# Moving two tables from one-hot lookup to gathers, widening the id-spread buffering, and reordering the per-block schedule of a DLRM interaction tower

A Trainium2 kernel in raw Bass, reviewed for correctness before it was run.

## The reference

~~~python
import numpy as np
import jax
import jax.numpy as jnp
def _softmax(x, axis=-1):
    return jax.nn.softmax(x, axis=axis)
def _gelu(x):
    return jax.nn.gelu(x, approximate=True)
def _silu(x):
    return jax.nn.silu(x)
def _sigmoid(x):
    return jax.nn.sigmoid(x)
def _layernorm(x, axis=-1, eps=1e-05):
    m = jnp.mean(x, axis=axis, keepdims=True)
    v = jnp.var(x, axis=axis, keepdims=True)
    return (x - m) / jnp.sqrt(v + eps)
def _scatter_add(tgt, idx, src, axis=0):
    return tgt.at[idx].add(src)
def _segment_sum(src, seg, n):
    return jax.ops.segment_sum(src, seg, n)
kernel_name = 'mk_dlrm_tower_d1_rec_r8_de96ea'
def setup_inputs(seed: int=0):
    np.random.seed(seed)
    _w = jnp.asarray
    def _rec_inputs():
        import jax
        import jax.numpy as jnp
        _tk = jax.random.key(seed)
        ids = jnp.stack([jax.random.randint(jax.random.fold_in(_tk, 200 + f), (512,), 0, v, jnp.int32) for f, v in enumerate([1000, 125000, 1250, 1250, 1250, 1250, 1000, 1250, 1250, 1250, 12500, 1000, 12500, 1250, 1000, 1250, 1000, 12500, 1000, 1250, 1000, 12500, 12500, 1250, 1000, 12500])], axis=1)
        tbl_0 = 0.05 * jax.random.normal(jax.random.fold_in(_tk, 500 + 0), (1000, 128), jnp.float32)
        tbl_1 = 0.05 * jax.random.normal(jax.random.fold_in(_tk, 500 + 1), (125000, 128), jnp.float32)
        tbl_2 = 0.05 * jax.random.normal(jax.random.fold_in(_tk, 500 + 2), (1250, 128), jnp.float32)
        tbl_3 = 0.05 * jax.random.normal(jax.random.fold_in(_tk, 500 + 3), (1250, 128), jnp.float32)
        tbl_4 = 0.05 * jax.random.normal(jax.random.fold_in(_tk, 500 + 4), (1250, 128), jnp.float32)
        tbl_5 = 0.05 * jax.random.normal(jax.random.fold_in(_tk, 500 + 5), (1250, 128), jnp.float32)
        tbl_6 = 0.05 * jax.random.normal(jax.random.fold_in(_tk, 500 + 6), (1000, 128), jnp.float32)
        tbl_7 = 0.05 * jax.random.normal(jax.random.fold_in(_tk, 500 + 7), (1250, 128), jnp.float32)
        tbl_8 = 0.05 * jax.random.normal(jax.random.fold_in(_tk, 500 + 8), (1250, 128), jnp.float32)
        tbl_9 = 0.05 * jax.random.normal(jax.random.fold_in(_tk, 500 + 9), (1250, 128), jnp.float32)
        tbl_10 = 0.05 * jax.random.normal(jax.random.fold_in(_tk, 500 + 10), (12500, 128), jnp.float32)
        tbl_11 = 0.05 * jax.random.normal(jax.random.fold_in(_tk, 500 + 11), (1000, 128), jnp.float32)
        tbl_12 = 0.05 * jax.random.normal(jax.random.fold_in(_tk, 500 + 12), (12500, 128), jnp.float32)
        tbl_13 = 0.05 * jax.random.normal(jax.random.fold_in(_tk, 500 + 13), (1250, 128), jnp.float32)
        tbl_14 = 0.05 * jax.random.normal(jax.random.fold_in(_tk, 500 + 14), (1000, 128), jnp.float32)
        tbl_15 = 0.05 * jax.random.normal(jax.random.fold_in(_tk, 500 + 15), (1250, 128), jnp.float32)
        tbl_16 = 0.05 * jax.random.normal(jax.random.fold_in(_tk, 500 + 16), (1000, 128), jnp.float32)
        tbl_17 = 0.05 * jax.random.normal(jax.random.fold_in(_tk, 500 + 17), (12500, 128), jnp.float32)
        tbl_18 = 0.05 * jax.random.normal(jax.random.fold_in(_tk, 500 + 18), (1000, 128), jnp.float32)
        tbl_19 = 0.05 * jax.random.normal(jax.random.fold_in(_tk, 500 + 19), (1250, 128), jnp.float32)
        tbl_20 = 0.05 * jax.random.normal(jax.random.fold_in(_tk, 500 + 20), (1000, 128), jnp.float32)
        tbl_21 = 0.05 * jax.random.normal(jax.random.fold_in(_tk, 500 + 21), (12500, 128), jnp.float32)
        tbl_22 = 0.05 * jax.random.normal(jax.random.fold_in(_tk, 500 + 22), (12500, 128), jnp.float32)
        tbl_23 = 0.05 * jax.random.normal(jax.random.fold_in(_tk, 500 + 23), (1250, 128), jnp.float32)
        tbl_24 = 0.05 * jax.random.normal(jax.random.fold_in(_tk, 500 + 24), (1000, 128), jnp.float32)
        tbl_25 = 0.05 * jax.random.normal(jax.random.fold_in(_tk, 500 + 25), (12500, 128), jnp.float32)
        _rk = jax.random.fold_in(_tk, 7)
        r_bottom_output = -0.000520686 + 1.00062 * jax.random.normal(jax.random.fold_in(_rk, 101), (512, 128), jnp.float32)
        W_top1 = 0.0456912 * jax.random.normal(jax.random.fold_in(_tk, 801), (479, 512), jnp.float32)
        W_top2 = 0.0441942 * jax.random.normal(jax.random.fold_in(_tk, 802), (512, 256), jnp.float32)
        W_top3 = 0.0625 * jax.random.normal(jax.random.fold_in(_tk, 803), (256, 1), jnp.float32)
        b_top1 = jnp.zeros((512,), jnp.float32)
        b_top2 = jnp.zeros((256,), jnp.float32)
        return (r_bottom_output, ids, tbl_0, tbl_1, tbl_2, tbl_3, tbl_4, tbl_5, tbl_6, tbl_7, tbl_8, tbl_9, tbl_10, tbl_11, tbl_12, tbl_13, tbl_14, tbl_15, tbl_16, tbl_17, tbl_18, tbl_19, tbl_20, tbl_21, tbl_22, tbl_23, tbl_24, tbl_25, W_top1, b_top1, W_top2, b_top2, W_top3)
    r_bottom_output, ids, tbl_0, tbl_1, tbl_2, tbl_3, tbl_4, tbl_5, tbl_6, tbl_7, tbl_8, tbl_9, tbl_10, tbl_11, tbl_12, tbl_13, tbl_14, tbl_15, tbl_16, tbl_17, tbl_18, tbl_19, tbl_20, tbl_21, tbl_22, tbl_23, tbl_24, tbl_25, W_top1, b_top1, W_top2, b_top2, W_top3 = _rec_inputs()
    def _L0_rec_setup():
        import jax, jax.numpy as jnp
        import numpy as np
        NUM_FEATURES = 27
        _TRIU_I, _TRIU_J = np.triu_indices(NUM_FEATURES, k=1)
        key = jax.random.key(seed)
        k1, k2 = jax.random.split(key)
        bottom_output = jax.random.normal(k1, (2048, 128), dtype=jnp.float32)
        embeddings = jax.random.normal(k2, (2048, 26, 128), dtype=jnp.float32)
        return {'bottom_output': bottom_output, 'embeddings': embeddings}
    _L0_rec_all = _L0_rec_setup()
    _L0_rec_in = {k: v for k, v in _L0_rec_all.items() if k in ()}
    del _L0_rec_all
    return {'r_bottom_output': r_bottom_output, 'ids': ids, 'tbl_0': tbl_0, 'tbl_1': tbl_1, 'tbl_2': tbl_2, 'tbl_3': tbl_3, 'tbl_4': tbl_4, 'tbl_5': tbl_5, 'tbl_6': tbl_6, 'tbl_7': tbl_7, 'tbl_8': tbl_8, 'tbl_9': tbl_9, 'tbl_10': tbl_10, 'tbl_11': tbl_11, 'tbl_12': tbl_12, 'tbl_13': tbl_13, 'tbl_14': tbl_14, 'tbl_15': tbl_15, 'tbl_16': tbl_16, 'tbl_17': tbl_17, 'tbl_18': tbl_18, 'tbl_19': tbl_19, 'tbl_20': tbl_20, 'tbl_21': tbl_21, 'tbl_22': tbl_22, 'tbl_23': tbl_23, 'tbl_24': tbl_24, 'tbl_25': tbl_25, 'W_top1': W_top1, 'b_top1': b_top1, 'W_top2': W_top2, 'b_top2': b_top2, 'W_top3': W_top3}
def reference(r_bottom_output, ids, tbl_0, tbl_1, tbl_2, tbl_3, tbl_4, tbl_5, tbl_6, tbl_7, tbl_8, tbl_9, tbl_10, tbl_11, tbl_12, tbl_13, tbl_14, tbl_15, tbl_16, tbl_17, tbl_18, tbl_19, tbl_20, tbl_21, tbl_22, tbl_23, tbl_24, tbl_25, W_top1, b_top1, W_top2, b_top2, W_top3):
    import jax
    import jax.numpy as jnp
    def _L0_rec_ref(bottom_output, embeddings):
        import jax, jax.numpy as jnp
        import numpy as np
        NUM_FEATURES = 27
        _TRIU_I, _TRIU_J = np.triu_indices(NUM_FEATURES, k=1)
        all_emb = jnp.concatenate([bottom_output[:, None, :], embeddings], axis=1)
        gram = jnp.einsum('bfd,bgd->bfg', all_emb, all_emb)
        return gram[:, _TRIU_I, _TRIU_J]
    e = jnp.stack([tbl_0[ids[:, 0]], tbl_1[ids[:, 1]], tbl_2[ids[:, 2]], tbl_3[ids[:, 3]], tbl_4[ids[:, 4]], tbl_5[ids[:, 5]], tbl_6[ids[:, 6]], tbl_7[ids[:, 7]], tbl_8[ids[:, 8]], tbl_9[ids[:, 9]], tbl_10[ids[:, 10]], tbl_11[ids[:, 11]], tbl_12[ids[:, 12]], tbl_13[ids[:, 13]], tbl_14[ids[:, 14]], tbl_15[ids[:, 15]], tbl_16[ids[:, 16]], tbl_17[ids[:, 17]], tbl_18[ids[:, 18]], tbl_19[ids[:, 19]], tbl_20[ids[:, 20]], tbl_21[ids[:, 21]], tbl_22[ids[:, 22]], tbl_23[ids[:, 23]], tbl_24[ids[:, 24]], tbl_25[ids[:, 25]]], axis=1)
    z = _L0_rec_ref(r_bottom_output, e)
    z = z.reshape(z.shape[0], -1)
    h = jnp.concatenate([z, r_bottom_output], axis=1)
    h = jnp.maximum(h @ W_top1 + b_top1, 0.0)
    h = jnp.maximum(h @ W_top2 + b_top2, 0.0)
    y = h @ W_top3
    return y
_drawn_inputs = setup_inputs
def setup_inputs(seed=0):
    import zlib
    import numpy as np
    out = dict(_drawn_inputs(seed))
    spreads = {'b_top1': (0.0, 0.1), 'b_top2': (0.0, 0.1)}
    factors = {}
    for name, (base, spread) in spreads.items():
        noise = np.random.default_rng([zlib.crc32(name.encode()), seed]).standard_normal(out[name].shape)
        drawn = base * np.exp(spread * noise) if base else spread * noise
        out[name] = jnp.asarray(drawn.astype(out[name].dtype))
    for name, factor in factors.items():
        out[name] = (out[name] * factor).astype(out[name].dtype)
    return out
~~~

## The kernel before

This version passed the check below.

~~~python
from contextlib import ExitStack
import concourse.bass as bass
from concourse import mybir
F32 = mybir.dt.float32
F32R = mybir.dt.float32r
I32 = mybir.dt.int32
ALU = mybir.AluOpType
ACT = mybir.ActivationFunctionType
ROWS = [1000, 125000, 1250, 1250, 1250, 1250, 1000, 1250, 1250, 1250, 12500, 1000, 12500,
        1250, 1000, 1250, 1000, 12500, 1000, 1250, 1000, 12500, 12500, 1250, 1000, 12500]
TABLES = len(ROWS)
P = 128
Q = 32
NQ = P // Q
BATCH = 512
BLOCKS = BATCH // P
D = 128
FEATS = TABLES + 1
ONEHOT = [f for f in range(TABLES) if ROWS[f] == min(ROWS)][:8]
GATHERED = [f for f in range(TABLES) if f not in ONEHOT]
VCH = 8
VROWS = min(ROWS) // VCH
ORDER = [0] + [1 + f for f in ONEHOT] + [1 + f for f in GATHERED]
DENSE = 1 + len(ONEHOT)
ACT_CODES = 1
TPT = 4
WIDE = len(GATHERED) % TPT
TILES = len(GATHERED) // TPT
SPAN = P // TPT // NQ
SPANS = Q // SPAN
GATHERS = WIDE + SPANS * TILES
PART = {"a": range(0, TILES // 2), "b": range(TILES // 2, TILES)}
KPAIR = (FEATS - 1) // 2
PAIRS = FEATS * KPAIR
KS = [(1, 6), (6, 10), (10, 14)]
ZCH = 3
ZROWS = PAIRS // ZCH
H1, H2 = 512, 256
N1, N2 = H1 // P, H2 // P
BANK = 512
GPB = SPAN // 2
def pair_rows():
    rows = []
    for k in range(1, KPAIR + 1):
        for f in range(FEATS):
            a, b = sorted((ORDER[f], ORDER[(f + k) % FEATS]))
            rows.append(a * FEATS - a * (a + 1) // 2 + b - a - 1)
    return rows
def build(nc, ids_gather, row_base, ids_onehot, bottom, table_rows, onehot_tables, w1_pairs, w1_bottom, b1,
          w2, b2, w3, out):
    with ExitStack() as ctx:
        def sb(name, shape, dt=F32):
            return ctx.enter_context(nc.sbuf_tensor(name, shape, dt))
        def psum(name, shape):
            return ctx.enter_context(nc.psum_tensor(name, shape, F32))
        def sem(name):
            return ctx.enter_context(nc.semaphore(name))
        NK = len(ONEHOT)
        ids_g = sb("ids_g", [P, BLOCKS * GATHERS], I32)
        base_sb = sb("base_sb", [P, BLOCKS * GATHERS], I32)
        rows_g = sb("rows_g", [P, BLOCKS * GATHERS], I32)
        ids_o = sb("ids_o", [NK, BATCH], I32)
        bottom_sb = sb("bottom_sb", [P, BLOCKS, D])
        w1p_sb = sb("w1p_sb", [ZROWS, ZCH, H1])
        w1b_sb = sb("w1b_sb", [P, H1])
        w2_sb = sb("w2_sb", [P, N1, H2])
        w3_sb = sb("w3_sb", [P, N2])
        b1_sb = sb("b1_sb", [P, N1])
        b2_sb = sb("b2_sb", [P, N2])
        ident = sb("ident", [P, P])
        first_ids = sb("first_ids", [VROWS, BATCH], I32)
        ids_r = sb("ids_r", [NK, BATCH], F32R)
        pick = sb("pick", [NK, NK, VROWS], F32R)
        ids_all = sb("ids_all", [VROWS, NK, BATCH])
        table = sb("table", [VROWS, NK, VCH, D])
        row_i = sb("row_i", [VROWS, VCH], I32)
        row_of = sb("row_of", [VROWS, VCH])
        minus_row = sb("minus_row", [VROWS, VCH])
        distance = sb("distance", [VROWS, BATCH])
        high = [sb(f"high{i}", [VROWS, VCH, D], F32R) for i in range(2)]
        low = [sb(f"low{i}", [VROWS, VCH, D], F32R) for i in range(2)]
        onehot = [sb(f"onehot{i}", [VROWS, VCH, BATCH], F32R) for i in range(2)]
        denseT = sb("denseT", [P, DENSE, BATCH])
        emb = sb("emb", [P, GATHERS, D])
        featT = sb("featT", [P, Q, NQ, Q])
        gram = sb("gram", [P, Q, FEATS])
        gramT = sb("gramT", [P, FEATS + KPAIR, Q])
        pairs = sb("pairs", [P, PAIRS])
        pairsT = sb("pairsT", [ZROWS, ZCH, P])
        h1T = sb("h1T", [P, N1, P])
        h2T = sb("h2T", [P, N2, P])
        y_sb = sb("y_sb", [1, BATCH])
        psT = {"a": psum("psTa", [P, 4, P]), "b": psum("psTb", [P, 4, P])}
        psG = [psum(f"psG{i}", [P, 2, BANK]) for i in range(2)]
        psZ = psum("psZ", [P, 4, P])
        psM = psum("psM", [P, 4, P])
        ids_in = sem("ids_in")
        first_ids_in = sem("first_ids_in")
        onehot_ids_in = sem("onehot_ids_in")
        ids_r_ready = sem("ids_r_ready")
        pick_ready = sem("pick_ready")
        spread_done = sem("spread_done")
        spread_out = sem("spread_out")
        bottom_in = sem("bottom_in")
        weights_in = sem("weights_in")
        table_in = [sem(f"table_in{k}") for k in range(NK)]
        rows_ready = sem("rows_ready")
        ident_zero = sem("ident_zero")
        ident_ready = sem("ident_ready")
        iota_done = sem("iota_done")
        row_of_ready = sem("row_of_ready")
        pad_ready = sem("pad_ready")
        high_ready = sem("high_ready")
        low_ready = sem("low_ready")
        onehot_dve = sem("onehot_dve")
        onehot_act = sem("onehot_act")
        distance_ready = sem("distance_ready")
        lookup_done = sem("lookup_done")
        lookup_out = sem("lookup_out")
        bottomT_done = sem("bottomT_done")
        bottomT_ready = sem("bottomT_ready")
        gathered = [sem(f"gathered{k}") for k in range(GATHERS)]
        transposed = {g: sem(f"transposed_{g}") for g in PART}
        feat_in = {g: sem(f"feat_in_{g}") for g in PART}
        wide_transposed = sem("wide_transposed")
        wide_in = sem("wide_in")
        dense_in = sem("dense_in")
        gram_done = sem("gram_done")
        gram_act = sem("gram_act")
        gram_dve = sem("gram_dve")
        gramT_ready = sem("gramT_ready")
        pairs_act = sem("pairs_act")
        pairs_dve = sem("pairs_dve")
        pairsT_done = sem("pairsT_done")
        pairsT_act = sem("pairsT_act")
        pairsT_dve = sem("pairsT_dve")
        h1_done = sem("h1_done")
        h1_act = sem("h1_act")
        h1_dve = sem("h1_dve")
        h2_done = sem("h2_done")
        h2_ready = sem("h2_ready")
        y_done = sem("y_done")
        y_ready = sem("y_ready")
        out_written = sem("out_written")
        WEIGHT_DMAS = 6
        def spread_psum(k):
            return (psZ, psM)[k % 2][0:VROWS].rearrange("p a b -> p (a b)")
        def gram_block(span, j):
            return psG[span % 2][Q * j:Q * (j + 1), :, 0:GPB * NQ * FEATS].rearrange(
                "p b (i s) -> p b i s", i=GPB)[:, :, :, j * FEATS:(j + 1) * FEATS]
        def gram_to(span, j):
            return gram[Q * j:Q * (j + 1), span * SPAN:(span + 1) * SPAN, :].rearrange(
                "p (b i) g -> p b i g", b=2)
        def feat_to(span, part):
            lo = DENSE + WIDE + TPT * PART[part].start
            hi = DENSE + WIDE + TPT * PART[part].stop
            return featT[:, span * SPAN:(span + 1) * SPAN, :, lo:hi].rearrange("p i j f -> p (i j) f")
        def feat_from(part):
            return psT[part][:, 0:len(PART[part]), :].rearrange("p q (f s) -> p s (q f)", f=TPT)
        def dense_from(t, span):
            return denseT[:, :, bass.ts(t, P)].rearrange("p f (j i) -> p i j f", j=NQ)[
                :, span * SPAN:(span + 1) * SPAN]
        def band(k0, k1):
            return bass.AP(gramT, k0 * Q, [[(FEATS + KPAIR) * Q, P], [Q, k1 - k0], [Q + 1, FEATS]])
        def pairs_to(k0, k1):
            return pairs[:, (k0 - 1) * FEATS:(k1 - 1) * FEATS].rearrange("p (k f) -> p k f", f=FEATS)
        block = ctx.enter_context(nc.Block())
        @block.sync
        def _(sp):
            sp.dma_start(ids_g[:], ids_gather).then_inc(ids_in, 16)
            sp.dma_start(base_sb[:], row_base).then_inc(ids_in, 16)
            sp.dma_start(first_ids[:], ids_onehot[0:1, :].to_broadcast([VROWS, BATCH])).then_inc(first_ids_in, 16)
            sp.dma_start(ids_o[:], ids_onehot).then_inc(onehot_ids_in, 16)
            for k in range(NK):
                if k >= 2:
                    sp.wait_ge(high_ready, k - 1)
                sp.dma_start(table[:, k], onehot_tables[k].rearrange("(p c) d -> p c d", c=VCH))\
                    .then_inc(table_in[k], 16)
                if k == 1:
                    sp.dma_start(bottom_sb[:], bottom.rearrange("(t p) d -> p t d", p=P)).then_inc(bottom_in, 16)
            sp.wait_ge(high_ready, NK)
            sp.dma_start(w1b_sb[:], w1_bottom).then_inc(weights_in, 16)
            sp.dma_start(w1p_sb[:], w1_pairs.rearrange("(c p) n -> p c n", c=ZCH)).then_inc(weights_in, 16)
            sp.dma_start(w2_sb[:], w2.rearrange("(c p) n -> p c n", c=N1)).then_inc(weights_in, 16)
            sp.dma_start(b1_sb[:], b1).then_inc(weights_in, 16)
            sp.dma_start(b2_sb[:], b2).then_inc(weights_in, 16)
            sp.dma_start(w3_sb[:], w3).then_inc(weights_in, 16)
            sp.wait_ge(y_ready, BLOCKS)
            sp.dma_start(out, y_sb[:]).then_inc(out_written, 16)
            sp.wait_ge(out_written, 16)
        @block.gpsimd
        def _(pool):
            nc.gpsimd.iota(row_i[:], pattern=[[1, VCH]], base=0, channel_multiplier=VCH).then_inc(iota_done, 1)
            nc.gpsimd.memset(ident[:], 0.0).then_inc(ident_zero, 1)
            pool.wait_ge(ident_zero, 1)
            nc.gpsimd.affine_select(out=ident[:], in_=ident[:], compare_op=ALU.not_equal, fill=1.0, base=0,
                                    pattern=[[-1, P]], channel_multiplier=1).then_inc(ident_ready, 1)
            pool.wait_ge(rows_ready, 1)
            def gather(t, k):
                if t > 0:
                    pool.wait_ge(gathered[k], 16 * t)
                col = t * GATHERS + k
                nc.gpsimd.indirect_dma_start(
                    out=emb[:, k, :], out_offset=None, in_=table_rows[:],
                    in_offset=bass.IndirectOffsetOnAxis(ap=rows_g[:, col:col + 1], axis=0),
                ).then_inc(gathered[k], 16)
            for t in range(BLOCKS):
                if t > 0:
                    pool.wait_ge(wide_transposed, t)
                for k in range(WIDE):
                    gather(t, k)
                for s in range(SPANS):
                    for part in PART:
                        if t > 0:
                            pool.wait_ge(transposed[part], SPANS * (t - 1) + s + 1)
                        for q in PART[part]:
                            gather(t, WIDE + s * TILES + q)
        @block.tensor
        def _(pe):
            def lookup(k):
                if k >= 2:
                    pe.wait_ge(lookup_out, k - 1)
                pe.wait_ge(high_ready, k + 1)
                for c in range(VCH):
                    if c < VCH - ACT_CODES:
                        pe.wait_ge(onehot_dve, k * (VCH - ACT_CODES) + c + 1)
                    else:
                        pe.wait_ge(onehot_act, k * ACT_CODES + c - (VCH - ACT_CODES) + 1)
                    nc.tensor.matmul(psG[k % 2][:, 0, :], high[k % 2][:, c, :], onehot[k % 2][:, c, :],
                                     start=(c == 0), stop=False)
                pe.wait_ge(low_ready, k + 1)
                for c in range(VCH):
                    last = nc.tensor.matmul(psG[k % 2][:, 0, :], low[k % 2][:, c, :], onehot[k % 2][:, c, :],
                                            start=False, stop=(c == VCH - 1))
                last.then_inc(lookup_done, 1)
            def transposes(t, s, first=False):
                for part in PART:
                    if not first:
                        pe.wait_ge(feat_in[part], SPANS * t + s)
                    if part == "a" and (s == 1 or s == 0 and first):
                        pe.wait_ge(wide_in, t + 1)
                    for n, q in enumerate(PART[part]):
                        k = WIDE + s * TILES + q
                        pe.wait_ge(gathered[k], 16 * t + 16)
                        last = nc.tensor.transpose(psT[part][:, n, :], emb[:, k, :], ident[:])
                    last.then_inc(transposed[part], 1)
            def wide_transposes(t):
                if isinstance(t, int) and t == 0:
                    pe.wait_ge(bottomT_ready, 1)
                else:
                    pe.wait_ge(feat_in["a"], SPANS * t + 1)
                for k in range(WIDE):
                    pe.wait_ge(gathered[k], 16 * t + 16)
                    last = nc.tensor.transpose(psT["a"][:, k, :], emb[:, k, :], ident[:])
                last.then_inc(wide_transposed, 1)
            def gram_products(t, s):
                for part in PART:
                    pe.wait_ge(feat_in[part], SPANS * t + s + 1)
                pe.wait_ge(wide_in, t + 1)
                pe.wait_ge(dense_in, SPANS * t + s + 1)
                for n in range(SPAN):
                    i = s * SPAN + n
                    col = n % GPB * NQ * FEATS
                    last = nc.tensor.matmul(
                        psG[s % 2][:, n // GPB, col:col + NQ * FEATS],
                        featT[:, i, :, :], featT[:, i, :, 0:FEATS], start=True, stop=True)
                last.then_inc(gram_done, 1)
            def taken_out(spans):
                pe.wait_ge(gram_act, spans)
                pe.wait_ge(gram_dve, spans)
            def pair_transposes(b):
                for c in range(ZCH):
                    if c == 0:
                        pe.wait_ge(pairs_dve, 2 * b + 1)
                    elif c == 1:
                        pe.wait_ge(pairs_act, b + 1)
                    else:
                        pe.wait_ge(pairs_dve, 2 * b + 2)
                    dst = psM[0:ZROWS, 0, :] if c == 2 else psZ[0:ZROWS, c, :]
                    last = nc.tensor.transpose(dst, pairs[:, c * ZROWS:(c + 1) * ZROWS], ident[:])
                    if c > 0:
                        last.then_inc(pairsT_done, 1)
            def layer1_bottom(b, n):
                nc.tensor.matmul(psG[n // 2][:, n % 2, 0:P], w1b_sb[:, n * P:(n + 1) * P],
                                 denseT[:, 0, bass.ts(b, P)], start=True, stop=False)
            def layer1_pairs(b):
                pe.wait_ge(pairsT_dve, b + 1)
                pe.wait_ge(pairsT_act, b + 1)
                for n in range(N1):
                    for c in range(ZCH):
                        last = nc.tensor.matmul(psG[n // 2][:, n % 2, 0:P], w1p_sb[:, c, n * P:(n + 1) * P],
                                                pairsT[:, c, :], start=False, stop=(c == ZCH - 1))
                    last.then_inc(h1_done, 1)
            def layer2(b):
                for c in range(N1):
                    if c % 2 == 0:
                        pe.wait_ge(h1_act, 2 * b + c // 2 + 1)
                    else:
                        pe.wait_ge(h1_dve, 2 * b + c // 2 + 1)
                    for m in range(N2):
                        last = nc.tensor.matmul((psM if m == 0 else psZ)[:, 0, :], w2_sb[:, c, m * P:(m + 1) * P],
                                                h1T[:, c, :], start=(c == 0), stop=(c == N1 - 1))
                        if c == N1 - 1:
                            last.then_inc(h2_done, 1)
            def layer3(b):
                pe.wait_ge(h2_ready, b + 1)
                for c in range(N2):
                    last = nc.tensor.matmul(psM[0:1, 1, :], w3_sb[:, c:c + 1], h2T[:, c, :],
                                            start=(c == 0), stop=(c == N2 - 1))
                last.then_inc(y_done, 1)
            pe.wait_ge(ids_r_ready, 1)
            pe.wait_ge(pick_ready, 1)
            for k in range(1, NK):
                if k >= 3:
                    pe.wait_ge(spread_out, k - 2)
                nc.tensor.matmul(spread_psum(k), pick[:, k, :], ids_r[:], start=True, stop=True)\
                    .then_inc(spread_done, 1)
            for k in range(NK):
                lookup(k)
                if k == 0:
                    pe.wait_ge(bottom_in, 16)
                    pe.wait_ge(ident_ready, 1)
                    for b in range(BLOCKS):
                        last = nc.tensor.transpose(psT["b"][:, b, :], bottom_sb[:, b, :], ident[:])
                    last.then_inc(bottomT_done, 1)
                elif k == 1:
                    wide_transposes(0)
                    transposes(0, 0, first=True)
                elif k <= SPANS:
                    transposes(0, k - 1)
            pe.wait_ge(pad_ready, 1)
            pe.wait_ge(lookup_out, NK)
            gram_products(0, 0)
            gram_products(0, 1)
            taken_out(1)
            gram_products(0, 2)
            transposes(1, 0)
            taken_out(2)
            gram_products(0, 3)
            wide_transposes(1)
            transposes(1, 1)
            pe.wait_ge(weights_in, 16 * WEIGHT_DMAS)
            def block_steps(t, last):
                taken_out(SPANS * t - 1)
                gram_products(t, 0)
                pair_transposes(t - 1)
                taken_out(SPANS * t)
                gram_products(t, 1)
                transposes(t, 2)
                taken_out(SPANS * t + 2)
                for n in range(N1):
                    layer1_bottom(t - 1, n)
                layer1_pairs(t - 1)
                pe.wait_ge(h1_act, 2 * t - 1)
                pe.wait_ge(h1_dve, 2 * t - 1)
                gram_products(t, 2)
                transposes(t, 3)
                if not last:
                    transposes(t + 1, 0)
                pe.wait_ge(h1_act, 2 * t)
                pe.wait_ge(h1_dve, 2 * t)
                gram_products(t, 3)
                if not last:
                    wide_transposes(t + 1)
                layer2(t - 1)
                if not last:
                    transposes(t + 1, 1)
                layer3(t - 1)
            with nc.tensor.Fori(1, BLOCKS - 1) as t:
                block_steps(t, False)
            block_steps(BLOCKS - 1, True)
            last_block = BLOCKS - 1
            taken_out(SPANS * BLOCKS - 1)
            layer1_bottom(last_block, 0)
            layer1_bottom(last_block, 1)
            taken_out(SPANS * BLOCKS)
            layer1_bottom(last_block, 2)
            layer1_bottom(last_block, 3)
            pair_transposes(last_block)
            layer1_pairs(last_block)
            layer2(last_block)
            layer3(last_block)
        @block.scalar
        def _(act):
            def split_high(k):
                if k >= 2:
                    act.wait_ge(lookup_done, k - 1)
                act.wait_ge(table_in[k], 16)
                nc.scalar.activation(high[k % 2][:], table[:, k], ACT.Copy).then_inc(high_ready, 1)
            def lookup_to_sbuf(k):
                act.wait_ge(lookup_done, k + 1)
                nc.scalar.activation(denseT[:, 1 + k, :], psG[k % 2][:, 0, :], ACT.Copy).then_inc(lookup_out, 1)
            def encode(k):
                act.wait_ge(row_of_ready, 2)
                if k == 0:
                    act.wait_ge(first_ids_in, 16)
                else:
                    act.wait_ge(spread_out, k)
                source = first_ids[:] if k == 0 else ids_all[:, k, :]
                for n in range(ACT_CODES):
                    c = VCH - ACT_CODES + n
                    if k + n > 0:
                        act.wait_ge(onehot_act, k * ACT_CODES + n)
                    nc.scalar.activation(distance[:], source, ACT.Abs, bias=minus_row[:, c:c + 1])\
                        .then_inc(distance_ready, 1)
                    act.wait_ge(distance_ready, k * ACT_CODES + n + 1)
                    nc.scalar.activation(onehot[k % 2][:, c, :], distance[:], ACT.Relu, scale=-1.0, bias=1.0)\
                        .then_inc(onehot_act, 1)
            def fill_wide(t):
                act.wait_ge(wide_transposed, t + 1)
                nc.scalar.activation(
                    featT[:, :, :, DENSE:DENSE + WIDE].rearrange("p i j f -> p (i j) f"),
                    psT["a"][:, 0:WIDE, :].rearrange("p f s -> p s f"), ACT.Copy).then_inc(wide_in, 1)
            def fill_dense(t, s):
                nc.scalar.activation(featT[:, s * SPAN:(s + 1) * SPAN, :, 0:DENSE], dense_from(t, s), ACT.Copy)\
                    .then_inc(dense_in, 1)
            def fill_gathered(t, s, part):
                act.wait_ge(transposed[part], SPANS * t + s + 1)
                nc.scalar.activation(feat_to(s, part), feat_from(part), ACT.Copy).then_inc(feat_in[part], 1)
            def take_gram(t, s):
                act.wait_ge(gram_done, SPANS * t + s + 1)
                nc.scalar.activation(gram_to(s, 0), gram_block(s, 0), ACT.Copy)
                nc.scalar.activation(gram_to(s, 1), gram_block(s, 1), ACT.Copy).then_inc(gram_act, 1)
            def pick_pairs(b):
                act.wait_ge(gramT_ready, b + 1)
                nc.scalar.activation(pairs_to(*KS[1]), band(*KS[1]), ACT.Copy).then_inc(pairs_act, 1)
            def pairsT_to_sbuf(b):
                act.wait_ge(pairsT_done, 2 * b + 2)
                nc.scalar.activation(pairsT[:, 2, :], psM[0:ZROWS, 0, :], ACT.Copy).then_inc(pairsT_act, 1)
            def relu1(b):
                for n in range(0, N1, 2):
                    act.wait_ge(h1_done, N1 * b + n + 1)
                    nc.scalar.activation(h1T[:, n, :], psG[n // 2][:, n % 2, 0:P], ACT.Relu,
                                         bias=b1_sb[:, n:n + 1]).then_inc(h1_act, 1)
            def relu2(b):
                for m in range(N2):
                    act.wait_ge(h2_done, N2 * b + m + 1)
                    last = nc.scalar.activation(h2T[:, m, :], (psM if m == 0 else psZ)[:, 0, :], ACT.Relu,
                                                bias=b2_sb[:, m:m + 1])
                last.then_inc(h2_ready, 1)
            def y_to_sbuf(b):
                act.wait_ge(y_done, b + 1)
                nc.scalar.activation(y_sb[:, bass.ts(b, P)], psM[0:1, 1, :], ACT.Copy).then_inc(y_ready, 1)
            def spread_to_sbuf(k):
                act.wait_ge(spread_done, k)
                nc.scalar.activation(ids_all[:, k, :], spread_psum(k), ACT.Copy).then_inc(spread_out, 1)
            act.wait_ge(ident_ready, 1)
            nc.scalar.activation(pick[:], ident[0:NK, 0:NK].unsqueeze(2).to_broadcast([NK, NK, VROWS]), ACT.Copy)\
                .then_inc(pick_ready, 1)
            for k in range(1, 3):
                spread_to_sbuf(k)
            split_high(0)
            encode(0)
            for k in range(3, 5):
                spread_to_sbuf(k)
            split_high(1)
            encode(1)
            for k in range(5, NK):
                spread_to_sbuf(k)
            for k in range(NK):
                lookup_to_sbuf(k)
                if k + 2 < NK:
                    split_high(k + 2)
                    encode(k + 2)
                if k == 0:
                    act.wait_ge(bottomT_done, 1)
                    nc.scalar.activation(denseT[:, 0, :], psT["b"][:].rearrange("p b s -> p (b s)"), ACT.Copy)\
                        .then_inc(bottomT_ready, 1)
                elif k <= SPANS:
                    if k == 1:
                        fill_wide(0)
                    fill_gathered(0, k - 1, "a")
                    fill_gathered(0, k - 1, "b")
            act.wait_ge(lookup_out, NK)
            for s in range(SPANS):
                fill_dense(0, s)
            take_gram(0, 0)
            take_gram(0, 1)
            take_gram(0, 2)
            fill_dense(1, 0)
            fill_gathered(1, 0, "b")
            take_gram(0, 3)
            fill_wide(1)
            fill_dense(1, 1)
            fill_gathered(1, 1, "b")
            pick_pairs(0)
            act.wait_ge(weights_in, 16 * WEIGHT_DMAS)
            def block_steps(t, last):
                take_gram(t, 0)
                pairsT_to_sbuf(t - 1)
                take_gram(t, 1)
                fill_dense(t, 2)
                fill_gathered(t, 2, "b")
                relu1(t - 1)
                take_gram(t, 2)
                fill_dense(t, 3)
                fill_gathered(t, 3, "b")
                if not last:
                    fill_dense(t + 1, 0)
                    fill_gathered(t + 1, 0, "b")
                take_gram(t, 3)
                if not last:
                    fill_wide(t + 1)
                relu2(t - 1)
                if not last:
                    fill_dense(t + 1, 1)
                    fill_gathered(t + 1, 1, "b")
                y_to_sbuf(t - 1)
                pick_pairs(t)
            with nc.scalar.Fori(1, BLOCKS - 1) as t:
                block_steps(t, False)
            block_steps(BLOCKS - 1, True)
            last_block = BLOCKS - 1
            pairsT_to_sbuf(last_block)
            relu1(last_block)
            relu2(last_block)
            y_to_sbuf(last_block)
        @block.vector
        def _(dve):
            def encode(k):
                if k == 0:
                    dve.wait_ge(first_ids_in, 16)
                else:
                    dve.wait_ge(spread_out, k)
                if k >= 2:
                    dve.wait_ge(lookup_done, k - 1)
                source = first_ids[:] if k == 0 else ids_all[:, k, :]
                for c in range(VCH - ACT_CODES):
                    nc.vector.tensor_scalar(onehot[k % 2][:, c, :], source, row_of[:, c:c + 1], None,
                                            ALU.is_equal).then_inc(onehot_dve, 1)
            def split_low(k):
                dve.wait_ge(high_ready, k + 1)
                dve.wait_ge(table_in[k], 16)
                nc.vector.tensor_tensor(low[k % 2][:], table[:, k], high[k % 2][:].bitcast(F32), ALU.subtract)\
                    .then_inc(low_ready, 1)
            def fill_gathered(t, s, part):
                dve.wait_ge(transposed[part], SPANS * t + s + 1)
                nc.vector.tensor_copy(feat_to(s, part), feat_from(part)).then_inc(feat_in[part], 1)
            def take_gram(t, s):
                dve.wait_ge(gram_done, SPANS * t + s + 1)
                nc.vector.tensor_copy(gram_to(s, 2), gram_block(s, 2))
                nc.vector.tensor_copy(gram_to(s, 3), gram_block(s, 3)).then_inc(gram_dve, 1)
            def transpose_gram(b):
                dve.wait_ge(gram_act, SPANS * b + SPANS)
                dve.wait_ge(gram_dve, SPANS * b + SPANS)
                nc.vector.transpose(gramT[:, 0:FEATS, :], gram[:].rearrange("p i g -> p g i"))
                nc.vector.transpose(gramT[:, FEATS:, :], gram[:, :, 0:KPAIR].rearrange("p i g -> p g i"))\
                    .then_inc(gramT_ready, 1)
            def pick_pairs(b):
                dve.wait_ge(gramT_ready, b + 1)
                nc.vector.tensor_copy(pairs_to(*KS[0]), band(*KS[0])).then_inc(pairs_dve, 1)
                nc.vector.tensor_copy(pairs_to(*KS[2]), band(*KS[2])).then_inc(pairs_dve, 1)
            def pairsT_to_sbuf(b):
                dve.wait_ge(pairsT_done, 2 * b + 1)
                nc.vector.tensor_copy(pairsT[:, 0:2, :], psZ[0:ZROWS, 0:2, :]).then_inc(pairsT_dve, 1)
            def relu1(b):
                for n in range(1, N1, 2):
                    dve.wait_ge(h1_done, N1 * b + n + 1)
                    nc.vector.tensor_scalar(h1T[:, n, :], psG[n // 2][:, n % 2, 0:P], b1_sb[:, n:n + 1], 0.0,
                                            ALU.add, ALU.max).then_inc(h1_dve, 1)
            dve.wait_ge(iota_done, 1)
            nc.vector.tensor_copy(row_of[:], row_i[:]).then_inc(row_of_ready, 1)
            nc.vector.tensor_scalar(minus_row[:], row_i[:], -1.0, None, ALU.mult).then_inc(row_of_ready, 1)
            dve.wait_ge(row_of_ready, 2)
            dve.wait_ge(ids_in, 32)
            nc.vector.tensor_tensor(rows_g[:], ids_g[:], base_sb[:], ALU.add).then_inc(rows_ready, 1)
            dve.wait_ge(onehot_ids_in, 16)
            nc.vector.tensor_copy(ids_r[:], ids_o[:]).then_inc(ids_r_ready, 1)
            for k in range(NK):
                encode(k)
                split_low(k)
                if k == 0:
                    nc.vector.memset(featT[:, :, :, FEATS:Q], 0.0).then_inc(pad_ready, 1)
            take_gram(0, 0)
            take_gram(0, 1)
            take_gram(0, 2)
            fill_gathered(1, 0, "a")
            take_gram(0, 3)
            transpose_gram(0)
            pick_pairs(0)
            fill_gathered(1, 1, "a")
            dve.wait_ge(weights_in, 16 * WEIGHT_DMAS)
            def block_steps(t, last):
                take_gram(t, 0)
                pairsT_to_sbuf(t - 1)
                take_gram(t, 1)
                fill_gathered(t, 2, "a")
                relu1(t - 1)
                take_gram(t, 2)
                fill_gathered(t, 3, "a")
                if not last:
                    fill_gathered(t + 1, 0, "a")
                take_gram(t, 3)
                transpose_gram(t)
                pick_pairs(t)
                if not last:
                    fill_gathered(t + 1, 1, "a")
            with nc.vector.Fori(1, BLOCKS - 1) as t:
                block_steps(t, False)
            block_steps(BLOCKS - 1, True)
            last_block = BLOCKS - 1
            pairsT_to_sbuf(last_block)
            relu1(last_block)
def kernel(**inputs):
    import numpy as _np
    import concourse.bacc as _bacc
    from concourse import mybir as _mybir
    from concourse.bass_utils import run_bass_kernel_spmd as _run
    x = {name: _np.ascontiguousarray(a) for name, a in inputs.items()}
    ids, w1 = x["ids"], x["W_top1"]
    wide = ids[:, GATHERED[:WIDE]].reshape(BLOCKS, NQ, Q, WIDE).transpose(2, 1, 0, 3).reshape(P, BLOCKS, WIDE)
    tiles = ids[:, GATHERED[WIDE:]].reshape(BLOCKS, NQ, SPANS, SPAN, TILES, TPT).transpose(5, 3, 1, 0, 2, 4)
    starts = _np.cumsum([0] + [ROWS[f] for f in GATHERED])[:-1].astype(ids.dtype)
    wide_base = _np.broadcast_to(starts[:WIDE], wide.shape)
    tile_base = _np.broadcast_to(starts[WIDE:].reshape(TILES, TPT).T[:, None, None, None, None, :], tiles.shape)
    ids_gather, row_base = (_np.concatenate([w, n.reshape(P, BLOCKS, SPANS * TILES)], axis=2)
                            for w, n in ((wide, tiles), (wide_base, tile_base)))
    laid = {
        "ids_gather": ids_gather.reshape(P, -1),
        "row_base": row_base.reshape(P, -1),
        "ids_onehot": ids[:, ONEHOT].T,
        "bottom": x["r_bottom_output"],
        "table_rows": _np.concatenate([x[f"tbl_{f}"] for f in GATHERED]),
        "w1_pairs": w1[_np.array(pair_rows())],
        "w1_bottom": w1[PAIRS:],
        "b1": x["b_top1"].reshape(N1, P).T,
        "w2": x["W_top2"],
        "b2": x["b_top2"].reshape(N2, P).T,
        "w3": x["W_top3"].reshape(N2, P).T,
    }
    for f in ONEHOT:
        laid[f"table_{f}"] = x[f"tbl_{f}"]
    laid = {name: _np.ascontiguousarray(a) for name, a in laid.items()}
    nc = _bacc.Bacc("TRN2", target_bir_lowering=False, num_devices=1)
    aps = {name: nc.dram_tensor(name, a.shape, _mybir.dt.from_np(a.dtype), kind="ExternalInput").ap()
           for name, a in laid.items()}
    out = nc.dram_tensor("y", (1, BATCH), _mybir.dt.float32, kind="ExternalOutput").ap()
    build(nc, aps["ids_gather"], aps["row_base"], aps["ids_onehot"], aps["bottom"], aps["table_rows"],
          [aps[f"table_{f}"] for f in ONEHOT], aps["w1_pairs"], aps["w1_bottom"], aps["b1"], aps["w2"],
          aps["b2"], aps["w3"], out)
    r = _run(nc, [laid], core_ids=[0])
    return r.results[0]["y"].reshape(BATCH, 1)
~~~

## The change

Only six of the eight 1000-row tables are now looked up by one-hot matmul. The other twenty tables are gathered, which fills five whole tiles per span and empties the separate "wide" path. The id spread rotates over four PSUM banks instead of two. Layer 1 runs in two halves, each starting once its own `psG` tensor is free, and transposes, feature fills and gram evacuations are reordered across TensorE, ScalarE and VectorE to shorten waits.

~~~diff
--- before.py
+++ after.py
@@ -15,17 +15,17 @@
 BATCH = 512
 BLOCKS = BATCH // P
 D = 128
 FEATS = TABLES + 1
-ONEHOT = [f for f in range(TABLES) if ROWS[f] == min(ROWS)][:8]
+ONEHOT = [f for f in range(TABLES) if ROWS[f] == min(ROWS)][:6]
 GATHERED = [f for f in range(TABLES) if f not in ONEHOT]
 VCH = 8
 VROWS = min(ROWS) // VCH
 ORDER = [0] + [1 + f for f in ONEHOT] + [1 + f for f in GATHERED]
-DENSE = 1 + len(ONEHOT)
 ACT_CODES = 1
 TPT = 4
 WIDE = len(GATHERED) % TPT
+DENSE = 1 + len(ONEHOT) + WIDE
 TILES = len(GATHERED) // TPT
 SPAN = P // TPT // NQ
 SPANS = Q // SPAN
 GATHERS = WIDE + SPANS * TILES
@@ -55,8 +55,9 @@
             return ctx.enter_context(nc.psum_tensor(name, shape, F32))
         def sem(name):
             return ctx.enter_context(nc.semaphore(name))
         NK = len(ONEHOT)
+        SPREAD_BANKS = 4
         ids_g = sb("ids_g", [P, BLOCKS * GATHERS], I32)
         base_sb = sb("base_sb", [P, BLOCKS * GATHERS], I32)
         rows_g = sb("rows_g", [P, BLOCKS * GATHERS], I32)
         ids_o = sb("ids_o", [NK, BATCH], I32)
@@ -143,18 +144,19 @@
         y_ready = sem("y_ready")
         out_written = sem("out_written")
         WEIGHT_DMAS = 6
         def spread_psum(k):
-            return (psZ, psM)[k % 2][0:VROWS].rearrange("p a b -> p (a b)")
+            return (psZ[0:VROWS].rearrange("p a b -> p (a b)"), psM[0:VROWS].rearrange("p a b -> p (a b)"),
+                    psG[0][0:VROWS, 1, :], psG[1][0:VROWS, 1, :])[k % SPREAD_BANKS]
         def gram_block(span, j):
             return psG[span % 2][Q * j:Q * (j + 1), :, 0:GPB * NQ * FEATS].rearrange(
                 "p b (i s) -> p b i s", i=GPB)[:, :, :, j * FEATS:(j + 1) * FEATS]
         def gram_to(span, j):
             return gram[Q * j:Q * (j + 1), span * SPAN:(span + 1) * SPAN, :].rearrange(
                 "p (b i) g -> p b i g", b=2)
         def feat_to(span, part):
-            lo = DENSE + WIDE + TPT * PART[part].start
-            hi = DENSE + WIDE + TPT * PART[part].stop
+            lo = DENSE + TPT * PART[part].start
+            hi = DENSE + TPT * PART[part].stop
             return featT[:, span * SPAN:(span + 1) * SPAN, :, lo:hi].rearrange("p i j f -> p (i j) f")
         def feat_from(part):
             return psT[part][:, 0:len(PART[part]), :].rearrange("p q (f s) -> p s (q f)", f=TPT)
         def dense_from(t, span):
@@ -204,9 +206,9 @@
                     out=emb[:, k, :], out_offset=None, in_=table_rows[:],
                     in_offset=bass.IndirectOffsetOnAxis(ap=rows_g[:, col:col + 1], axis=0),
                 ).then_inc(gathered[k], 16)
             for t in range(BLOCKS):
-                if t > 0:
+                if t > 0 and WIDE:
                     pool.wait_ge(wide_transposed, t)
                 for k in range(WIDE):
                     gather(t, k)
                 for s in range(SPANS):
@@ -236,28 +238,27 @@
             def transposes(t, s, first=False):
                 for part in PART:
                     if not first:
                         pe.wait_ge(feat_in[part], SPANS * t + s)
-                    if part == "a" and (s == 1 or s == 0 and first):
+                    if part == "a" and s == (0 if first else 1) and WIDE:
                         pe.wait_ge(wide_in, t + 1)
                     for n, q in enumerate(PART[part]):
                         k = WIDE + s * TILES + q
                         pe.wait_ge(gathered[k], 16 * t + 16)
                         last = nc.tensor.transpose(psT[part][:, n, :], emb[:, k, :], ident[:])
                     last.then_inc(transposed[part], 1)
-            def wide_transposes(t):
-                if isinstance(t, int) and t == 0:
-                    pe.wait_ge(bottomT_ready, 1)
-                else:
+            def wide_transposes(t, first=False):
+                if not WIDE:
+                    return
+                if not first:
                     pe.wait_ge(feat_in["a"], SPANS * t + 1)
                 for k in range(WIDE):
                     pe.wait_ge(gathered[k], 16 * t + 16)
                     last = nc.tensor.transpose(psT["a"][:, k, :], emb[:, k, :], ident[:])
                 last.then_inc(wide_transposed, 1)
             def gram_products(t, s):
                 for part in PART:
                     pe.wait_ge(feat_in[part], SPANS * t + s + 1)
-                pe.wait_ge(wide_in, t + 1)
                 pe.wait_ge(dense_in, SPANS * t + s + 1)
                 for n in range(SPAN):
                     i = s * SPAN + n
                     col = n % GPB * NQ * FEATS
@@ -282,12 +283,12 @@
                         last.then_inc(pairsT_done, 1)
             def layer1_bottom(b, n):
                 nc.tensor.matmul(psG[n // 2][:, n % 2, 0:P], w1b_sb[:, n * P:(n + 1) * P],
                                  denseT[:, 0, bass.ts(b, P)], start=True, stop=False)
-            def layer1_pairs(b):
+            def layer1_pairs(b, parts):
                 pe.wait_ge(pairsT_dve, b + 1)
                 pe.wait_ge(pairsT_act, b + 1)
-                for n in range(N1):
+                for n in parts:
                     for c in range(ZCH):
                         last = nc.tensor.matmul(psG[n // 2][:, n % 2, 0:P], w1p_sb[:, c, n * P:(n + 1) * P],
                                                 pairsT[:, c, :], start=False, stop=(c == ZCH - 1))
                     last.then_inc(h1_done, 1)
@@ -309,23 +310,28 @@
                                             start=(c == 0), stop=(c == N2 - 1))
                 last.then_inc(y_done, 1)
             pe.wait_ge(ids_r_ready, 1)
             pe.wait_ge(pick_ready, 1)
-            for k in range(1, NK):
-                if k >= 3:
-                    pe.wait_ge(spread_out, k - 2)
+            def spread(k):
+                if k > SPREAD_BANKS:
+                    pe.wait_ge(spread_out, k - SPREAD_BANKS)
                 nc.tensor.matmul(spread_psum(k), pick[:, k, :], ids_r[:], start=True, stop=True)\
                     .then_inc(spread_done, 1)
+            for k in range(1, 1 + SPREAD_BANKS):
+                spread(k)
             for k in range(NK):
                 lookup(k)
                 if k == 0:
+                    for later in range(1 + SPREAD_BANKS, NK):
+                        spread(later)
                     pe.wait_ge(bottom_in, 16)
                     pe.wait_ge(ident_ready, 1)
                     for b in range(BLOCKS):
                         last = nc.tensor.transpose(psT["b"][:, b, :], bottom_sb[:, b, :], ident[:])
                     last.then_inc(bottomT_done, 1)
                 elif k == 1:
-                    wide_transposes(0)
+                    pe.wait_ge(bottomT_ready, 1)
+                    wide_transposes(0, first=True)
                     transposes(0, 0, first=True)
                 elif k <= SPANS:
                     transposes(0, k - 1)
             pe.wait_ge(pad_ready, 1)
@@ -334,11 +340,11 @@
             gram_products(0, 1)
             taken_out(1)
             gram_products(0, 2)
             transposes(1, 0)
+            wide_transposes(1)
             taken_out(2)
             gram_products(0, 3)
-            wide_transposes(1)
             transposes(1, 1)
             pe.wait_ge(weights_in, 16 * WEIGHT_DMAS)
             def block_steps(t, last):
                 taken_out(SPANS * t - 1)
@@ -346,23 +352,26 @@
                 pair_transposes(t - 1)
                 taken_out(SPANS * t)
                 gram_products(t, 1)
                 transposes(t, 2)
-                taken_out(SPANS * t + 2)
-                for n in range(N1):
-                    layer1_bottom(t - 1, n)
-                layer1_pairs(t - 1)
+                for half in range(2):
+                    taken_out(SPANS * t + 1 + half)
+                    for n in (2 * half, 2 * half + 1):
+                        layer1_bottom(t - 1, n)
+                    layer1_pairs(t - 1, (2 * half, 2 * half + 1))
+                if not last:
+                    transposes(t, 3)
                 pe.wait_ge(h1_act, 2 * t - 1)
                 pe.wait_ge(h1_dve, 2 * t - 1)
                 gram_products(t, 2)
-                transposes(t, 3)
-                if not last:
+                if last:
+                    transposes(t, 3)
+                else:
                     transposes(t + 1, 0)
+                    wide_transposes(t + 1)
                 pe.wait_ge(h1_act, 2 * t)
                 pe.wait_ge(h1_dve, 2 * t)
                 gram_products(t, 3)
-                if not last:
-                    wide_transposes(t + 1)
                 layer2(t - 1)
                 if not last:
                     transposes(t + 1, 1)
                 layer3(t - 1)
@@ -375,10 +384,11 @@
             layer1_bottom(last_block, 1)
             taken_out(SPANS * BLOCKS)
             layer1_bottom(last_block, 2)
             layer1_bottom(last_block, 3)
+            pe.wait_ge(y_ready, last_block)
             pair_transposes(last_block)
-            layer1_pairs(last_block)
+            layer1_pairs(last_block, range(N1))
             layer2(last_block)
             layer3(last_block)
         @block.scalar
         def _(act):
@@ -406,13 +416,15 @@
                     act.wait_ge(distance_ready, k * ACT_CODES + n + 1)
                     nc.scalar.activation(onehot[k % 2][:, c, :], distance[:], ACT.Relu, scale=-1.0, bias=1.0)\
                         .then_inc(onehot_act, 1)
             def fill_wide(t):
-                act.wait_ge(wide_transposed, t + 1)
-                nc.scalar.activation(
-                    featT[:, :, :, DENSE:DENSE + WIDE].rearrange("p i j f -> p (i j) f"),
-                    psT["a"][:, 0:WIDE, :].rearrange("p f s -> p s f"), ACT.Copy).then_inc(wide_in, 1)
+                if WIDE:
+                    act.wait_ge(wide_transposed, t + 1)
+                    nc.scalar.activation(denseT[:, DENSE - WIDE:, bass.ts(t, P)], psT["a"][:, 0:WIDE, :], ACT.Copy)\
+                        .then_inc(wide_in, 1)
             def fill_dense(t, s):
+                if WIDE:
+                    act.wait_ge(wide_in, t + 1)
                 nc.scalar.activation(featT[:, s * SPAN:(s + 1) * SPAN, :, 0:DENSE], dense_from(t, s), ACT.Copy)\
                     .then_inc(dense_in, 1)
             def fill_gathered(t, s, part):
                 act.wait_ge(transposed[part], SPANS * t + s + 1)
@@ -446,20 +458,21 @@
                 nc.scalar.activation(ids_all[:, k, :], spread_psum(k), ACT.Copy).then_inc(spread_out, 1)
             act.wait_ge(ident_ready, 1)
             nc.scalar.activation(pick[:], ident[0:NK, 0:NK].unsqueeze(2).to_broadcast([NK, NK, VROWS]), ACT.Copy)\
                 .then_inc(pick_ready, 1)
-            for k in range(1, 3):
-                spread_to_sbuf(k)
+            spread_to_sbuf(1)
+            spread_to_sbuf(2)
             split_high(0)
             encode(0)
-            for k in range(3, 5):
-                spread_to_sbuf(k)
+            spread_to_sbuf(3)
             split_high(1)
             encode(1)
-            for k in range(5, NK):
-                spread_to_sbuf(k)
+            spread_to_sbuf(4)
             for k in range(NK):
                 lookup_to_sbuf(k)
+                if k == 0:
+                    for later in range(5, NK):
+                        spread_to_sbuf(later)
                 if k + 2 < NK:
                     split_high(k + 2)
                     encode(k + 2)
                 if k == 0:
@@ -476,14 +489,14 @@
                 fill_dense(0, s)
             take_gram(0, 0)
             take_gram(0, 1)
             take_gram(0, 2)
+            fill_gathered(1, 0, "b")
+            fill_wide(1)
             fill_dense(1, 0)
-            fill_gathered(1, 0, "b")
             take_gram(0, 3)
-            fill_wide(1)
+            fill_gathered(1, 1, "b")
             fill_dense(1, 1)
-            fill_gathered(1, 1, "b")
             pick_pairs(0)
             act.wait_ge(weights_in, 16 * WEIGHT_DMAS)
             def block_steps(t, last):
                 take_gram(t, 0)
@@ -491,23 +504,28 @@
                 take_gram(t, 1)
                 fill_dense(t, 2)
                 fill_gathered(t, 2, "b")
                 relu1(t - 1)
-                take_gram(t, 2)
                 fill_dense(t, 3)
-                fill_gathered(t, 3, "b")
-                if not last:
+                if last:
+                    take_gram(t, 2)
+                    fill_gathered(t, 3, "b")
+                else:
+                    fill_gathered(t, 3, "b")
+                    take_gram(t, 2)
+                    fill_gathered(t + 1, 0, "b")
+                    fill_wide(t + 1)
                     fill_dense(t + 1, 0)
-                    fill_gathered(t + 1, 0, "b")
                 take_gram(t, 3)
-                if not last:
-                    fill_wide(t + 1)
                 relu2(t - 1)
                 if not last:
+                    fill_gathered(t + 1, 1, "b")
                     fill_dense(t + 1, 1)
-                    fill_gathered(t + 1, 1, "b")
+                if last:
+                    pick_pairs(t)
                 y_to_sbuf(t - 1)
-                pick_pairs(t)
+                if not last:
+                    pick_pairs(t)
             with nc.scalar.Fori(1, BLOCKS - 1) as t:
                 block_steps(t, False)
             block_steps(BLOCKS - 1, True)
             last_block = BLOCKS - 1
@@ -585,11 +603,14 @@
                 pairsT_to_sbuf(t - 1)
                 take_gram(t, 1)
                 fill_gathered(t, 2, "a")
                 relu1(t - 1)
-                take_gram(t, 2)
-                fill_gathered(t, 3, "a")
-                if not last:
+                if last:
+                    take_gram(t, 2)
+                    fill_gathered(t, 3, "a")
+                else:
+                    fill_gathered(t, 3, "a")
+                    take_gram(t, 2)
                     fill_gathered(t + 1, 0, "a")
                 take_gram(t, 3)
                 transpose_gram(t)
                 pick_pairs(t)
@@ -607,9 +628,9 @@
     from concourse import mybir as _mybir
     from concourse.bass_utils import run_bass_kernel_spmd as _run
     x = {name: _np.ascontiguousarray(a) for name, a in inputs.items()}
     ids, w1 = x["ids"], x["W_top1"]
-    wide = ids[:, GATHERED[:WIDE]].reshape(BLOCKS, NQ, Q, WIDE).transpose(2, 1, 0, 3).reshape(P, BLOCKS, WIDE)
+    wide = ids[:, GATHERED[:WIDE]].reshape(BLOCKS, P, WIDE).transpose(1, 0, 2)
     tiles = ids[:, GATHERED[WIDE:]].reshape(BLOCKS, NQ, SPANS, SPAN, TILES, TPT).transpose(5, 3, 1, 0, 2, 4)
     starts = _np.cumsum([0] + [ROWS[f] for f in GATHERED])[:-1].astype(ids.dtype)
     wide_base = _np.broadcast_to(starts[:WIDE], wide.shape)
     tile_base = _np.broadcast_to(starts[WIDE:].reshape(TILES, TPT).T[:, None, None, None, None, :], tiles.shape)
~~~

## The check

The check is the build for the chip, then a run in the instruction-level simulator with its race detector on. The run must end, and the outputs must be finite and agree with the reference within bounds. The ways it can end:

A. it passes
B. a data race: two accesses to the same memory (SBUF, PSUM or DRAM) that nothing orders, a PSUM bank conflict among them
C. a semaphore race: a wait that different increments can meet, or an increment or clear that is not ordered with a wait and can change what the wait sees
D. deadlock or hang: instructions wait on each other for ever, whether the build finds the cycle, the simulator stops, or the run times out
E. NaN or inf turns up in an output or on the way
F. wrong values: finite, but they differ from the reference by more than the check allows
G. a read of memory that was never written or still holds another tile's data, or an access out of bounds
H. the build refuses the kernel: no space, an operand or instruction that the hardware rules do not allow, or a check of the builder such as low-precision accumulation
I. the chip stops the program with an error

## The review, before the run

**Constants.** `ONEHOT` has 6 entries and `GATHERED` 20, so `WIDE = 0`, `TILES = 5`, `GATHERS = 20` and `DENSE = 7`. `PART` gives a = 2 tiles and b = 3 tiles, and both fit `psT` with its 4 slots. `feat_to` covers columns 7..15 and 15..27, and `fill_dense` covers 0..7. The pad memset covers 27..32, so every column of `featT` is written.

**Empty wide path.** Every wide access on the engines is guarded by `if WIDE`, an early return, or an empty range. No wait on `wide_in` or `wide_transposed` is emitted, so their missing increments cannot hang. On the host, `ids[:, []].reshape(4, 128, 0)` is legal, and concatenation leaves (128, 4, 20) in int32. `pair_rows` follows `ORDER`, so the W1 rows move with the features.

**Spread banks.** k = 1..5 map to psM, psG0 bank 1, psG1 bank 1, psZ, psM.
- Only k = 5 reuses a bank. It waits `spread_out >= 1`, which is exactly the read of k = 1.
- Lookups write bank 0 of `psG`. `lookup(0)` waits `high_ready >= 1`, after ScalarE's read of spread 2. `lookup(1)` waits 2, after spread 3.
- ScalarE asks for spread 5 after `lookup_to_sbuf(0)`. TensorE issues it right after `lookup(0)`, so there is no cycle.
- `gram_products(0, ...)` takes both banks after `lookup_out >= 6`, later in ScalarE order than every spread read.

**Prologue.** With NK = 6, k = 1..4 still cover all four spans of block 0 on TensorE and ScalarE. `bottomT_ready` is now waited on unconditionally at k = 1, which protects `psT["b"]` and `denseT[:, 0]`.

**Loop trip t = 1, counts.**
- Layer 1 half 0 waits `taken_out(5)`, the evacuation of gram (1,0) from psG0. Half 1 waits `taken_out(6)` for psG1. The accumulation groups sit in separate banks, and `h1_done` still rises in the order n = 0..3.
- `transposes(1,3)` waits `feat_in >= 7`. Both engines give it with `fill_gathered(1,2)`, placed before `relu1`.
- `gram_products(1,2)` needs h1 counts of 1, `feat_in` 7 and `dense_in` 7. All are issued earlier.
- `transposes(2,0)` needs `feat_in >= 8`. Both engines now fill (1,3) before `take_gram(1,2)`, so the changed order agrees on all three.
- `gram_products(1,3)` needs 8 and 8, and h1 counts of 2. `transposes(2,1)` needs 9, which ScalarE and VectorE supply before anything that waits on it.
- `layer3` needs `h2_ready`, and `relu2` stands before `fill_gathered(2,1,"b")`.

No cycle appears. Trip 2 shifts every count by the same amounts. The last block keeps the old order of gram 2 and transpose 3 on all three engines.

**featT reuse.** `fill_dense(t,3)` and `fill_gathered(t,3)` overwrite span 3, last read by gram (t-1,3). Both engines saw `gram_done >= 4t` in the previous block. Spans 0 and 1 of t+1 are filled only after `take_gram(t,0)` and `take_gram(t,1)`.

**Gathers.** Each reuse of an `emb` slot waits `transposed[part]` for the same span one block earlier. Each `gathered[k]` climbs 16 per block, with one DMA in flight per semaphore.

**Least trusted place: psM at the end.** In the last block ScalarE does `pick_pairs(3)` before `y_to_sbuf(2)`. The `pairs_act` wait therefore no longer implies that `psM[0:1, 1, :]` has been read, yet `pair_transposes(3)` writes bank psM. The added `pe.wait_ge(y_ready, last_block)` requires 3, which is y for blocks 0, 1 and 2. ScalarE reaches it without needing that TensorE work: `layer3(2)` is already issued, and `gramT_ready` depends on VectorE alone. Inside the loop y still precedes `pick_pairs`, so the old implication holds there.

**Other reuse.** `h1T`, `pairsT`, `pairs`, `gram` and `gramT` keep their earlier orderings. For example, VectorE's `transpose_gram(t)` waits `gram_act >= 4t+4`, after ScalarE's `pick_pairs(t-1)`.

**Space and numerics.** Tables, `ids_all` and `denseT` shrink by more than `emb` grows. PSUM stays at 8 banks. Row indices stay below 2^24, so the row-base add is exact, and gathered rows are exact fp32.

Chances: A 91%, B 3%, C 1%, D 2%, E 0.5%, F 1%, G 0.5%, H 1%, I 0%.

Forecast: A.

## The result

The version passed the check.

## An earlier try

An earlier version of this change failed with a data race:

~~~text
PsumBankConflict: PSUM bank conflict (core 0): PE WRITE(psM) and the earlier Activation READ(psM) both use PSUM bank 7, partitions 0-31, and nothing orders them: the earlier instruction is Activation instruction #79 and engine PE is only synchronized with Activation instructions through #78. Two engines may not access one 2048-byte PSUM bank within the same 32-partition quadrant at the same time, reads included and whether or not their bytes overlap (here partitions 0-0 on Activation and 0-116 on PE): the bank is one single-ported RAM per partition and the hardware does not arbitrate. On trn2 the NEFF runs to completion and NRT reports TRAINIUM_NC_ERROR_TYPE_PSUM_COLLISION (NRT_EXEC_COMPLETED_WITH_ERR, code 1004), a colliding read can return corrupted data and a colliding Activation or DVE write is mostly dropped; measured for every pairing of a PE write, an Activation read or write and a DVE read or write in one block, clean across quadrants and across banks. Order the two with a semaphore wait, or put them on different banks. (neuron-cc's scheduler fences such pairs, in a pass concourse does not run; Tile serializes the accesses to each PSUM bank.)
[cut]
~~~

From that version to this one:

~~~diff
--- before.py
+++ after.py
@@ -385,6 +385,7 @@
             taken_out(SPANS * BLOCKS)
             layer1_bottom(last_block, 2)
             layer1_bottom(last_block, 3)
+            pe.wait_ge(y_ready, last_block)
             pair_transposes(last_block)
             layer1_pairs(last_block, range(N1))
             layer2(last_block)
@@ -519,8 +520,11 @@
                 if not last:
                     fill_gathered(t + 1, 1, "b")
                     fill_dense(t + 1, 1)
-                pick_pairs(t)
+                if last:
+                    pick_pairs(t)
                 y_to_sbuf(t - 1)
+                if not last:
+                    pick_pairs(t)
             with nc.scalar.Fori(1, BLOCKS - 1) as t:
                 block_steps(t, False)
             block_steps(BLOCKS - 1, True)
~~~

## Why

**The bank that decided it: psM.** ScalarE's `y_to_sbuf(b)` reads `psM[0:1, 1, :]`. TensorE's `pair_transposes` writes `psM[0:ZROWS, 0, :]` for `c == 2`, and `ZROWS` is 351 / 3 = 117. The bytes are disjoint, but both touch one bank in partitions 0-31, so they need an order. The Trainium skill's "PSUM — Partial Sum Buffer" page says accesses by two engines collide by bank and quadrant, not by address.

Inside the loop the order comes from ScalarE's program order. `y_to_sbuf(t - 1)` stands before `pick_pairs(t)`, and `pair_transposes(t)` waits `pe.wait_ge(pairs_act, b + 1)` before its `c == 2` write. Seeing that increment therefore also covers the earlier y read.

In the last block ScalarE does `pick_pairs(t)` first, so `pairs_act` reaching 4 says nothing about the read of y for block 2. There `pe.wait_ge(y_ready, last_block)` supplies the order: 3 increments are those of blocks 0, 1 and 2. It cannot hang. In TensorE's code `layer3(2)` and all gram products stand before the wait, so ScalarE has all it needs from TensorE to pass `pick_pairs(3)` and reach `y_to_sbuf(2)`.

**The earlier try.** It had `pick_pairs(t)` before `y_to_sbuf(t - 1)` in every block and no `y_ready` wait on TensorE. The tool reported partition 0-0 on Activation and 0-116 on PE, in psM, with PE synchronized one Activation instruction short of the read. That matches a wait on `pick_pairs` followed by an uncovered `y_to_sbuf`.

By reading, both edits are needed. With only the new wait, the next trip's `pair_transposes` would still race. With only the loop order restored, the tail would. Neither half alone was run. The message does not name the trip, but its numbers fit one. Counting ScalarE's activations of that version from 1, the 78th is `pick_pairs(1)` and the 79th is `y_to_sbuf(0)`, both in the loop's first trip, so the write is `pair_transposes(1)` in the next trip.

**Layer 1 in halves.** Half 0 writes psG0 and waits `taken_out(SPANS * t + 1)`. Half 1 writes psG1 and waits for `SPANS * t + 2`. Each n has its own bank, so the later `start=True` of `layer1_bottom` cannot clear another group's bits. `gram_products(t, 2)` waits for h1 counts of `2 * t - 1`, one relu on each engine for psG0. A half waiting for one span fewer could overwrite a gram not yet read out (not run).

**Empty wide path.** `WIDE` is 20 % 4 = 0. `wide_transposed` is never incremented, and `if t > 0 and WIDE` keeps the Pool from waiting on it. With the old `if t > 0`, the Pool would stop at t = 1 (not run). The early return in `wide_transposes` also avoids using `last` after an empty loop. `DENSE` is 7, so `fill_dense`, `feat_to` and the pad cover `featT` columns 0 to 31.

**Spread banks.** Spreads 1 to 5 use psM, psG0 bank 1, psG1 bank 1, psZ and psM. Spread 5 waits for `spread_out` of 1, the read of spread 1. TensorE issues it after `lookup(0)`, and ScalarE asks for it after `lookup_to_sbuf(0)`. The first grams take both psG banks only after `lookup_out` reaches 6, behind every spread read on ScalarE.

**Reordered span 3.** `transposes(t, 3)` needs `feat_in` of `4t + 3`, given by the span 2 fills. `transposes(t + 1, 0)` needs `4t + 4`, given by the span 3 fills that ScalarE and VectorE now do before `take_gram(t, 2)`.

**Not settled.** The run exercises only `WIDE = 0`. The rewritten wide branches, including `denseT[:, DENSE - WIDE:, bass.ts(t, P)]`, are not run in this version. No timing is shown.

## On a chip

No chip run is shown. The PSUM skill page says a bank collision on trn2 lets the run finish with status 1004 and possibly wrong data, so the orders above matter there too. Speed on the chip, and whether the float32r lookup products round there as they do in the simulator, rest on nothing shown.

## The review in hindsight

The forecast was right. The deciding step was the section on psM at the end: it saw that with `pick_pairs(3)` ahead of `y_to_sbuf(2)` "The `pairs_act` wait therefore no longer implies that `psM[0:1, 1, :]` has been read". It then tied the added wait to a count of 3 and checked that ScalarE could reach it without the blocked TensorE work. It also noted that in the loop y still comes first. The earlier try raced between the same two statements, `y_to_sbuf` and `pair_transposes`; by its instruction numbers it was caught in the loop, not at the end. One clause of the review is too strong: `gramT_ready` does not depend on VectorE alone, since `transpose_gram` also waits for `gram_act`, but ScalarE gives those counts before `pick_pairs(3)`.

The last paragraph on reuse is thin. `h1T`, `pairsT` and `pairs` are called safe with a single example, taken from `gram` and `gramT`. The lines do hold: for instance ScalarE's next `pairsT_to_sbuf` follows `relu2`, whose `h2_done` wait comes after every layer 1 read of `pairsT`. The review did not show this.

## What to carry to other kernels

When two instructions on one engine swap places, list every wait elsewhere that counted on the later one to cover the earlier one; an increment on one instruction says nothing of the instructions that stand after it. Check PSUM by bank and quadrant, since disjoint columns still conflict. If the order differs between the loop body and the peeled last trip, look at the next use of the bank after each of them separately.
